# A change to a kernel

A Trainium2 kernel in raw Bass. Each change is traced through the code before it is run; then its result is given, and at the end why.

## The inputs

From the reference program:

~~~python
kernel_name = 'mk_flamingo_gated_d2_seqx_r8_3d45a7'
~~~

The reference program's inputs, by name, type and shape:

~~~text
x: float32 [8, 128, 512]
ctx_4096: float32 [8, 128, 512]
mask_1x1xSxS2_ff0: float32 [1, 1, 128, 128]
g_xattn: float32 [2]
g_ffn: float32 [2]
L0_ffn_W_base: float32 [512, 512]
L0_ffn_b_base: float32 [512]
L0_ffn_W_gate: float32 [8, 512]
L0_ffn_A: float32 [8, 16, 512]
L0_ffn_B: float32 [8, 512, 16]
L1_xattn_Wq: float32 [4096, 512]
L1_xattn_Wk: float32 [1024, 512]
L1_xattn_Wv: float32 [1024, 512]
L1_xattn_Wo: float32 [512, 4096]
L1_xattn_q_norm_w: float32 [128]
L1_xattn_k_norm_w: float32 [128]
L1_ffn_lora_A: float32 [8, 16, 512]
L1_ffn_lora_B: float32 [8, 512, 16]
L1_ffn_W: float32 [512, 512]
L1_ffn_bias: float32 [512]
L1_ffn_lora_weights: float32 [8]
~~~

## The kernel

This version passes the check below. Parts that the changes do not touch are left out, as marked.

~~~python
from contextlib import ExitStack
import concourse.bass as bass
from concourse import mybir
F32 = mybir.dt.float32
F32R = mybir.dt.float32r
ALU = mybir.AluOpType
ACT = mybir.ActivationFunctionType
AX = mybir.AxisListType
P = 128
B = 8
D = 512
CH = D // P
G = 8
HG = 4
E = 8
# ... lines 16 to 21 stand in the diff
(K_FWD, V_RE, V_IM, W_RE, W_IM, C_INV1, C_INV2, O_INV1, O_INV2, IDENT) = range(10)
N_DFT = 10
def need(eng, sem, value, hold=False):
    if isinstance(value, int) and value <= 0:
        return
    eng.wait_ge(sem, value)
    if hold and not isinstance(value, int):
        eng.nop(nofuse=True)
def cols(start, n):
    return slice(start, start + n) if isinstance(start, int) else bass.ds(start, n)
def flamingo_kernel(nc, x, ctx_n, ctx_t, mask, gates, dft_d, wbase_d, wag_d, bb_d, bcat_d,
# ... lines 33 to 42 stand in the diff
            return top.enter_context(nc.semaphore(name))
        def sb(name, shape, dt=F32):
            return top.enter_context(nc.sbuf_tensor(name, shape, dt))
        pair = [top.enter_context(nc.psum_tensor(f"pair{i}", [P, 1024], F32)) for i in range(4)]
        bank = [pair[i // 2][:, i % 2 * 512:(i % 2 + 1) * 512] for i in range(8)]
        with ExitStack() as first:
            def early(name, shape):
                return first.enter_context(nc.sbuf_tensor(name, shape, F32))
# ... lines 51 to 55 left out
            wbase = early("wbase", [P, CH, D])
            bcat, bb = early("bcat", [P, D]), early("bb", [P, D])
# ... lines 58 to 64 stand in the diff
        wkv_hi1, wkv_lo1 = sb("wkv_hi1", [P, CH * 2 * P], F32R), sb("wkv_lo1", [P, CH * 2 * P], F32R)
# ... lines 66 to 72 stand in the diff
        wq_hi = [(wq_hi0, wq_hi1)[i // CH][:, i % CH, :] for i in range(2 * CH)]
        wq_lo = [(wq_lo0, wq_lo1)[i // CH][:, i % CH, :] for i in range(2 * CH)]
        xres = sb("xres", [P, B * D])
        nT_hi = sb("nT_hi", [P, CH, B * P], F32R)
        nT_lo = sb("nT_lo", [P, CH, B * P], F32R)
        cT_hi = sb("cT_hi", [P, CH, B * P], F32R)
        cT_lo = sb("cT_lo", [P, CH, B * P], F32R)
        gate = sb("gate", [P, 4])
        ident = sb("ident", [P, P])
# ... lines 82 to 104 stand in the diff
        d_mv = sb("d_mv", [P, 2, 2])
        d_rstd = sb("d_rstd", [P, 2])
        w1 = wq_raw
        lA, lBc = wkv_raw[:, 0:D], wkv_raw[:, D:2 * D]
        bg = wo_raw[:, 0, :]
        n3 = (wo_raw[:, 1, :], wo_raw[:, 2, :], wo_raw[:, 3, :])
        y = (wkv_raw[:, 0:D], wkv_raw[:, D:2 * D])
# ... lines 112 to 123 stand in the diff
        wsum = sb("wsum", [P, CH])
# ... lines 125 to 141 left out
        n2 = sb("n2", [P, D])
# ... lines 143 to 160 stand in the diff
        ld_c = [sem(f"a_ctx_loaded{i}") for i in range(2)]
# ... lines 162 to 168 left out
        ident_done = sem("a_ident")
# ... lines 170 to 177 left out
        picked = sem("a_lag_steps")
# ... lines 179 to 184 left out
        w_fwd = sem("a_lag_weights_transformed")
# ... lines 186 to 198 left out
        hw_copied = sem("a_hw_copied")
# ... lines 200 to 206 left out
        g_copied = sem("a_g_copied")
# ... lines 208 to 211 left out
        ld_wq = [sem(f"c_wq_loaded{c}") for c in range(CH)]
        ld_wo = [sem(f"c_wo_loaded{h}") for h in range(HG)]
        ld_wkv = sem("c_wkv_loaded")
        ld_mask = sem("c_mask_loaded")
        ld_norm = [sem("c_q_norm_loaded"), sem("c_k_norm_loaded")]
        wq_h = sem("c_wq_high")
        wq_l = sem("c_wq_low")
        wkv_h = sem("c_wkv_high")
        wkv_l = sem("c_wkv_low")
        wqk_done = sem("c_wqk")
        wo_h = sem("c_wo_high")
# ... lines 223 to 238 stand in the diff
        maxed = sem("c_max")
        p_l = sem("c_p_low")
# ... lines 241 to 248 stand in the diff
        qk_eps = sem("c_qk_eps")
        qk_root = sem("c_qk_root")
        ld_d = [sem(f"d_loaded{i}") for i in range(5)]
        coefd = sem("d_coef")
        folded = sem("d_folded")
        we_sum = sem("d_weight_sum")
# ... lines 255 to 260 left out
        turned = sem("d_turned")
# ... lines 262 to 266 left out
        PICK = 4
# ... lines 268 to 274 left out
        def on(n):
            return 0 <= n < N
        def batch(n, first):
            return n - first if 0 <= n - first < B else None
        def chunk(n, first):
            return n - first if 0 <= n - first < CH else None
        def turning(n):
            return batch(n, TURN) or None
        def at(n):
            return slice(n % B * P, (n % B + 1) * P)
# ... lines 285 to 290 stand in the diff
# ... lines 291 to 316 left out
                sp.dma_start(wkv_raw[:], wkv_d[0]).then_inc(ld_wkv, 16)
                for c in range(CH):
# ... lines 319 to 325 stand in the diff
                    load_turned_ctx(b - 1)
                load_turned_ctx(B - 1)
# ... lines 328 to 350 stand in the diff
                        sp.wait_ge(stored[b % 2], 16 * (b // 2))
                    sp.dma_start(out[b], y[b % 2]).then_inc(stored[b % 2], 16)
# ... lines 353 to 355 left out
            def _(pool):
# ... lines 357 to 377 left out
                def low_turned_ctx(b):
                    here = slice(b * P, (b + 1) * P)
                    pool.wait_ge(ct_hi, b + 1)
                    pool.tensor_tensor(cT_lo[:, :, here], ctxt[:], cT_hi[:, :, here].bitcast(F32),
                                       ALU.subtract).then_inc(ct_lo, 1)
# ... lines 383 to 389 stand in the diff
                        pool.wait_ge(bias_gated, 1)
                    pool.wait_ge(h_norm, b + 1)
                    pool.tensor_tensor(xb(b), xb(b), bb[:], ALU.add).then_inc(h_bias, 1)
# ... lines 393 to 416 left out
                def low_wo(g, h):
                    pool.wait_ge(wo_h, HG * g + h + 1)
                    if g == 0 and h == 0:
                        pool.wait_ge(w_norm, B)
                        pool.wait_ge(h_out, B)
                    pool.tensor_tensor(wo_lo[:, h, :], wo_raw[:, h, :], wo_hi[:, h, :].bitcast(F32),
# ... lines 423 to 430 stand in the diff
                    pool.tensor_scalar(qkse[:], qkss[:], P * RMS_EPS, None, ALU.add).then_inc(qk_eps, 1)
# ... lines 432 to 457 left out
                def slot(n):
# ... lines 459 to 461 left out
                    if b is not None:
                        k = b % 2
                        pool.wait_ge(d_stats, 2 * b + 2)
                        pool.tensor_scalar(d_mv[:, k, 1:2], d_mv[:, k, 1:2], LN_EPS, None,
                                           ALU.add).then_inc(d_root, 1)
# ... lines 467 to 472 stand in the diff
                        for c in WQ_AT.get(n % B, ()):
                            low_wq(g + 1, c)
                    c = chunk(n, FOLD + 2)
                    if c is not None:
# ... lines 477 to 493 stand in the diff
                        pool.wait_ge(d_norm, b + 1)
                        pool.tensor_tensor(xb(b), xb(b), bg, ALU.add).then_inc(d_bias, 1)
# ... lines 496 to 509 left out
                low_rows(5)
                g_scale(6)
# ... lines 512 to 518 stand in the diff
            @block.scalar
            def _(act):
# ... lines 521 to 557 left out
                def copy_hw(b):
                    act.wait_ge(hw_trans, b + 1)
                    act.activation(hwT[:], h_bank[:, 0:P], ACT.Copy).then_inc(hw_copied, 1)
# ... lines 561 to 569 stand in the diff
# ... lines 570 to 579 left out
                def high_wo(g, h):
                    act.wait_ge(ld_wo[h], 16 * g + 16)
                    need(act, y_done, B * g)
                    if g == 0 and h == 0:
                        act.wait_ge(o_prod, 4 * B)
                    act.activation(wo_hi[:, h, :], wo_raw[:, h, :], ACT.Copy).then_inc(wo_h, 1)
                def high_out(n):
                    need(act, o_done, n + 1)
# ... lines 588 to 616 stand in the diff
                                   ACT.Copy).then_inc(t_h, 1)
# ... lines 618 to 656 left out
                def slot(n):
# ... lines 658 to 672 stand in the diff
                        for k in WQ_AT.get(b, ()):
                            high_wq(g + 1, k)
                    if c is not None:
# ... lines 676 to 691 stand in the diff
# ... lines 692 to 713 left out
# ... lines 714 to 732 stand in the diff
            def _(pe):
                def three_pass(out, l_hi, l_lo, r_hi, r_lo, start, stop):
                    pe.matmul(out, l_hi, r_hi, start=start, stop=False)
                    pe.matmul(out, l_hi, r_lo, start=False, stop=False)
                    return pe.matmul(out, l_lo, r_hi, start=False, stop=stop)
# ... lines 738 to 800 left out
                def turn_out(b):
# ... lines 802 to 807 left out
                    for c in range(CH):
                        t = pe.transpose(n2_bank(b)[:, c * P:(c + 1) * P], n2[:, c * P:(c + 1) * P],
# ... lines 810 to 862 stand in the diff
                    if n % B == 0:
# ... lines 864 to 894 stand in the diff
                        w = slice(h * P, (h + 1) * P)
                        t = three_pass(y_bank, oT_hi[:, w], oT_lo[:, w], wo_hi[:, h, :], wo_lo[:, h, :],
                                       h == 0, h == HG - 1)
                    t.then_inc(y_done, 1)
                def probs_v(n):
                    need(pe, p_h, n + 1)
                    need(pe, p_l, n + 1)
                    need(pe, o_h, n)
                    need(pe, o_l, n)
                    if n == 0:
                        pe.wait_ge(h_added, B)
                    three_pass(o_bank, v_hi[:, n % RING, :], v_lo[:, n % RING, :],
                               pT_hi[:], pT_lo[:], True, True).then_inc(o_done, 1)
                def fold(c, n):
# ... lines 909 to 919 stand in the diff
# ... lines 920 to 922 left out
                    t.then_inc(turned, 1)
# ... lines 924 to 934 stand in the diff
# ... lines 935 to 940 left out
                def a_slot(b):
# ... lines 942 to 973 left out
# ... lines 974 to 1003 stand in the diff
                        feed_forward(batch(n, FEED))
# ... lines 1005 to 1034 left out
                base_products(6, (2, 3))
# ... lines 1036 to 1053 stand in the diff
                def statistics(b, stat, mv, done, root):
# ... lines 1055 to 1147 left out
                def add_out(n):
                    b = n % B
                    need(dve, y_done, n + 1)
# ... lines 1151 to 1157 stand in the diff
                            dve.wait_ge(d_norm, b - 1)
                        dve.bn_stats(d_stat[:, k, :], xb(b)).then_inc(d_stats, 1)
                        dve.wait_ge(d_stats, 2 * b + 1)
                        dve.bn_aggr(d_mv[:, k, :], d_stat[:, k, :]).then_inc(d_stats, 1)
# ... lines 1162 to 1176 stand in the diff
                def reciprocals(n):
                    need(dve, exped, n + 1)
                    need(dve, normed, n)
                    dve.reciprocal(erec[:], esum[:]).then_inc(recip, 1)
                def sum_squares(n):
# ... lines 1182 to 1203 stand in the diff
# ... lines 1204 to 1226 left out
                def a_slot(b):
# ... lines 1228 to 1247 left out
                        f_last(b + 2)
# ... lines 1249 to 1286 stand in the diff
                        dve.wait_ge(ld_d[1], 16)
                        dve.wait_ge(ld_d[2], 16)
                        dve.tensor_scalar(coef[:], lw[:], 2.0, None, ALU.mult).then_inc(coefd, 1)
                        dve.wait_ge(coefd, 1)
                        dve.tensor_scalar(lBc, lBc, coef[:], None, ALU.mult).then_inc(coefd, 1)
                    if batch(n, FEED + 1) is not None:
                        add_batch(batch(n, FEED + 1))
                    if batch(n, NORM) is not None:
                        norm_batch(batch(n, NORM))
                    if turning(n):
# ... lines 1297 to 1313 left out
                dve.tensor_scalar(wqk[:], wqk[:], norm_w[:, 1:2], None, ALU.mult).then_inc(wqk_done, 1)
                sum_squares(0)
# ... lines 1316 to 1337 stand in the diff
# ... lines 1338 to 1352 left out
    return np.ascontiguousarray(np.stack(m, axis=1).astype(np.float32))
def kernel(**inputs):
# ... lines 1355 to 1362 left out
    laid = {
# ... lines 1364 to 1370 stand in the diff
        "wag": np.concatenate([chunked(a["L0_ffn_A"].reshape(ER, D)), chunked(a["L0_ffn_W_gate"])], axis=2),
# ... lines 1372 to 1398 left out
~~~

## The check

Each version is built for the chip and then run in the instruction-level simulator with its race detector on. The run must end, and the outputs must be finite and agree with the reference within bounds. A version can fail by a data race, a semaphore race, a deadlock, NaN or inf, wrong values, a read of memory that it has not written, or a refusal by the build. The simulator fills memory that was never written with NaN and refuses most reads of bytes that still belong to an earlier tile.

## Change 1, to the kernel above

~~~diff
--- before.py
+++ after.py
@@ -16,6 +16,7 @@
 R = 16
 ER = E * R
 TOPK = 9
+BL = P // 32
 NEG = -(2.0 ** 127)
 LN_EPS = 1e-5
 RMS_EPS = 1e-5
@@ -33,10 +34,10 @@
                     wq_d, wkv_d, wo_d, qn_d, kn_d, lA_d, lB_d, lw_d, w1_d, b1_d, out):
     N = G * B
     RING = 4
-    WKV_AT = 0
-    WQ_AT = {2: (0,), 3: (1,), 4: (2,), 5: (3,)}
+    WKV_AT, WO_AT = 0, 3
+    WQ_AT = {1: (0,), 2: (1,), 4: (2,), 5: (3,)}
     FOLD = N - B
-    STAT, NORM, TURN, FEED = N - B + 3, N - B + 4, N - B + 5, N - B + 6
+    STAT, NORM, TURN, FEED = N - B + 4, N - B + 5, N - B + 6, N - B + 7
     CLOSING = N - 2
     with ExitStack() as top:
         def sem(name):
@@ -58,7 +59,7 @@
             wlagn, wT = early("wlagn", [P, CH, P]), early("wT", [P, D])
             nx, ctxt = early("nx", [P, D]), early("ctxt", [P, CH, P])
             ctxn = early("ctxn", [P, 2, D])
-            n1, spare = early("n1", [P, D]), early("spare", [P, D])
+            n1, n2T = early("n1", [P, D]), early("n2T", [P, D])
         wo_raw = sb("wo_raw", [P, HG, D])
         wo_hi = sb("wo_hi", [P, HG, D], F32R)
         wo_lo = sb("wo_lo", [P, HG, D], F32R)
@@ -66,7 +67,7 @@
         wq_hi1, wq_lo1 = sb("wq_hi1", [P, CH, D], F32R), sb("wq_lo1", [P, CH, D], F32R)
         pT_hi, pT_lo = sb("pT_hi", [P, HG * P], F32R), sb("pT_lo", [P, HG * P], F32R)
         oT_hi, oT_lo = sb("oT_hi", [P, HG * P], F32R), sb("oT_lo", [P, HG * P], F32R)
-        score, probn = sb("score", [P, HG, P]), sb("probn", [P, HG, P])
+        score, p_blocks = sb("score", [P, BL, P]), sb("p_blocks", [P, HG * P])
         wkv_hi = [sb("wkv_hi0", [P, CH * 2 * P], F32R), wkv_hi1]
         wkv_lo = [sb("wkv_lo0", [P, CH * 2 * P], F32R), wkv_lo1]
         wq_hi0, wq_lo0 = sb("wq_hi0", [P, CH, D], F32R), sb("wq_lo0", [P, CH, D], F32R)
@@ -82,23 +83,22 @@
         neghalf = sb("neghalf", [P, 8])
         wq_raw = sb("wq_raw", [P, CH, D])
         wkv_raw = sb("wkv_raw", [P, CH * 2 * P])
-        maskt = sb("maskt", [P, P])
         norm_w = sb("norm_w", [P, 2])
         qksq = sb("qksq", [P, HG + 1, P])
         qkss = sb("qkss", [P, HG + 1])
         qkse = sb("qkse", [P, HG + 1])
         qkr = sb("qkr", [P, HG + 1])
         qkn = sb("qkn", [P, HG + 1, P])
-        qT_hi = sb("qT_hi", [P, HG * P], F32R)
-        qT_lo = sb("qT_lo", [P, HG * P], F32R)
-        kT = sb("kT", [P, 2, P], F32R)
+        qk_blocks = sb("qk_blocks", [P, (HG + 1) * P])
+        qkT = [sb(f"qkT{i}", [P, BL, HG + 1, P // BL]) for i in range(2)]
+        kT = sb("kT", [P, P])
         v_hi = sb("v_hi", [P, RING, P], F32R)
         v_lo = sb("v_lo", [P, RING, P], F32R)
-        prob = sb("prob", [P, HG, P])
+        prob = sb("prob", [P, BL, P])
         wqk = sb("wqk", [P, 1])
-        nmax = sb("nmax", [P, HG])
-        esum = sb("esum", [P, HG])
-        erec = sb("erec", [P, HG])
+        nmax = sb("nmax", [P, BL])
+        esum = sb("esum", [P, BL])
+        erec = sb("erec", [P, BL])
         lw = sb("lw", [P, 1])
         coef = sb("coef", [P, 1])
         d_stat = sb("d_stat", [P, 2, 6])
@@ -112,12 +112,15 @@
         we_hi, we_lo = cT_hi[:, :, 0:D], cT_lo[:, :, 0:D]
         tT_hi, tT_lo = nT_hi, nT_lo
         dft = sb("dft", [P, N_DFT, P])
-        wag = sb("wag", [P, CH, ER + E])
+        maskt = dft[:, 0:BL, :]
+        with ExitStack() as routing:
+            wag = routing.enter_context(nc.sbuf_tensor("wag", [P, CH, ER + E], F32))
+        pTf = sb("pTf", [P, HG * P])
+        sb("beside_pTf", [P, CH * (ER + E) - HG * P])
         gates_in = sb("gates_in", [P, 4])
         f_stat = sb("f_stat", [P, 6])
         f_mv = sb("f_mv", [P, 2])
         f_sc = sb("f_sc", [P, 2])
-        n2T = sb("n2T", [P, D])
         top8 = sb("top8", [P, CH, 8])
         ninth = sb("ninth", [P, CH, 8])
         ntop = sb("ntop", [P, CH])
@@ -143,18 +146,33 @@
         wr_bank, wi_bank, k_banks, corr_bank = bank[0], bank[1], (bank[3], bank[2]), bank[4]
         h_bank, base_bank, route_bank = bank[5], bank[6], bank[7]
         eg = route_bank[:, ER + 2 * E:ER + 3 * E]
+        def turned_rows(b):
+            return n2T[:] if b < B - 1 else dft[:, W_IM:W_IM + CH, :].rearrange("p m t -> p (m t)")
         def q_spectrum(b):
             return base_bank if b == 1 else corr_bank
         def n2_bank(b):
             return wi_bank if b < B - 1 else route_bank
-        s_bank = pair[0][:].rearrange("p (h i t) -> p h i t", h=HG, i=2)
-        q_bank = bank[2]
-        kv_bank = pair[1][:, HG * P:(HG + 2) * P]
-        qk_bank = pair[1][:, 0:(HG + 1) * P].rearrange("p (h t) -> p h t", h=HG + 1)
-        v_bank = pair[1][:, (HG + 1) * P:(HG + 2) * P]
-        kt_bank = pair[1][:, (HG + 2) * P:(HG + 3) * P]
-        qt_bank, pt_bank, o_bank, y_bank = bank[4:8]
-        t_bank, f_banks = bank[2], (bank[3], bank[4])
+        s_bank = bank[0].rearrange("p (i t) -> p i t", i=BL)
+        o_bank, y_bank = bank[6], bank[7]
+        def buf(n):
+            return 1 + (n % 2 if n >= 3 else 0)
+        def last_in_buf(n):
+            return n if n < 3 else (0 if n == 3 else n - 1)
+        def q_bank(n):
+            return bank[2 * buf(n)]
+        def kv_bank(n):
+            return pair[buf(n)][:, HG * P:(HG + 2) * P]
+        def qk_bank(n):
+            return pair[buf(n)][:, 0:(HG + 1) * P].rearrange("p (h t) -> p h t", h=HG + 1)
+        def v_bank(n):
+            return pair[buf(n)][:, (HG + 1) * P:(HG + 2) * P]
+        def queries(n, i):
+            return qkT[n % 2][:, i, 0:HG, :].rearrange("p h y -> p (h y)")
+        qk_dram = [nc.dram_tensor(f"qk_scratch{i}", (BL, P // BL, BL, (HG + 1) * P // BL), F32, kind="Internal").ap()
+                   for i in range(2)]
+        p_dram = [nc.dram_tensor(f"p_scratch{i}", (BL, P // BL, BL, HG * P // BL), F32, kind="Internal").ap()
+                  for i in range(2)]
+        t_bank, fold_bank, f_banks = bank[1], bank[1], (bank[2], bank[3])
         ld_g = sem("a_gates_loaded")
         CUTS = (0, 1, 3, B)
         ld_x = [sem(f"a_x_loaded{i}") for i in range(3)]
@@ -223,16 +241,19 @@
         wo_l = sem("c_wo_low")
         s_done = sem("c_scores")
         qkv_done = sem("c_qkv")
-        qk_turned = sem("c_qk_turned")
-        pt_done = sem("c_probs_turned")
+        qk_turned = sem("c_qk_blocks_turned")
+        p_turned = sem("c_prob_blocks_turned")
+        qk_out = [sem(f"c_qk_blocks_written{i}") for i in range(2)]
+        p_out = [sem(f"c_prob_blocks_written{i}") for i in range(2)]
+        qk_in = [sem(f"c_qk_exchanged{i}") for i in range(2)]
+        p_in = [sem(f"c_probs_exchanged{i}") for i in range(2)]
         o_done = sem("c_o")
         y_done = sem("c_y")
         o_h = sem("c_o_high")
         p_h = sem("c_p_high")
         exped = sem("c_exp")
         qk_sq = sem("c_qk_squared")
-        q_h = sem("c_q_high")
-        k_h = sem("c_k_high")
+        k_h = sem("c_keys_scaled")
         v_h = sem("c_v_high")
         y_add = sem("c_y_added")
         masked = sem("c_scores_masked")
@@ -241,8 +262,6 @@
         o_l = sem("c_o_low")
         recip = sem("c_sum_reciprocal")
         qk_ss = sem("c_qk_squares_summed")
-        q_l = sem("c_q_low")
-        k_l = sem("c_k_low")
         v_l = sem("c_v_low")
         qk_nat = sem("c_qk_normed")
         normed = sem("c_probs_normed")
@@ -285,6 +304,8 @@
         def slots(slot):
             for n in range(1, FEED + B + 1):
                 slot(n)
+        def landed(n):
+            return 16 * (n // 2 + 1)
         with nc.Block() as block:
             @block.sync
             def _(sp):
@@ -319,7 +340,6 @@
                     sp.dma_start(wq_raw[:, c, :], wq_d[c]).then_inc(ld_wq[c], 16)
                 sp.dma_start(norm_w[:, 0:1], qn_d[:]).then_inc(ld_norm[0], 16)
                 sp.dma_start(norm_w[:, 1:2], kn_d[:]).then_inc(ld_norm[1], 16)
-                sp.dma_start(maskt[:], mask[:]).then_inc(ld_mask, 16)
                 for b in range(3, B):
                     if b > 3:
                         load_ctx(b)
@@ -328,23 +348,72 @@
                 sp.wait_ge(corr, B)
                 for h in range(HG):
                     sp.dma_start(wo_raw[:, h, :], wo_d[h]).then_inc(ld_wo[h], 16)
-                for g in range(1, G):
+                def load_wkv(g):
                     sp.wait_ge(wkv_l, 2 * g)
                     sp.dma_start(wkv_raw[:], wkv_d[g]).then_inc(ld_wkv, 16)
-                    for c in range(CH):
-                        sp.wait_ge(wq_l, CH * (g - 1) + c + 1)
-                        sp.dma_start(wq_raw[:, c, :], wq_d[CH * g + c]).then_inc(ld_wq[c], 16)
-                    for h in range(HG):
-                        sp.wait_ge(wo_l, HG * (g - 1) + h + 1)
-                        sp.dma_start(wo_raw[:, h, :], wo_d[HG * g + h]).then_inc(ld_wo[h], 16)
-                sp.dma_start(lw[:], lw_d[:]).then_inc(ld_d[2], 16)
-                sp.wait_ge(wkv_l, 2 * G)
-                sp.dma_start(lA, lA_d[:]).then_inc(ld_d[0], 16)
-                sp.dma_start(lBc, lB_d[:]).then_inc(ld_d[1], 16)
-                sp.wait_ge(wq_l, CH * G)
-                sp.dma_start(w1[:], w1_d[:]).then_inc(ld_d[3], 16)
-                sp.wait_ge(wo_l, HG * G)
-                sp.dma_start(bg, b1_d[:]).then_inc(ld_d[4], 16)
+                def load_wq(g, c):
+                    sp.wait_ge(wq_l, CH * (g - 1) + c + 1)
+                    sp.dma_start(wq_raw[:, c, :], wq_d[CH * g + c]).then_inc(ld_wq[c], 16)
+                def load_wo(g, h):
+                    sp.wait_ge(wo_l, HG * (g - 1) + h + 1)
+                    sp.dma_start(wo_raw[:, h, :], wo_d[HG * g + h]).then_inc(ld_wo[h], 16)
+                def write_blocks(n, tile, dram, turned, read, done):
+                    sp.wait_ge(turned, n + 1)
+                    if n >= 2:
+                        sp.wait_ge(read[n % 2], landed(n - 2))
+                    q = P // BL
+                    for i in range(BL):
+                        sp.dma_start(dram[n % 2][:, :, i, :].rearrange("j z r -> z j r"),
+                                     tile[i * q:(i + 1) * q, :].rearrange("z (j r) -> z j r", j=BL)).then_inc(
+                                         done[n % 2], 16)
+                def write_qk(n):
+                    write_blocks(n, qk_blocks, qk_dram, qk_turned, qk_in, qk_out)
+                def write_probs(n):
+                    write_blocks(n, p_blocks, p_dram, p_turned, p_in, p_out)
+                def read_qk(n):
+                    sp.wait_ge(qk_out[n % 2], BL * landed(n))
+                    need(sp, s_done, n - 1)
+                    sp.dma_start(qkT[n % 2][:].rearrange("p i h y -> p (i h y)"),
+                                 qk_dram[n % 2].rearrange("j z i r -> (j z) (i r)")).then_inc(qk_in[n % 2], 16)
+                def read_probs(n):
+                    sp.wait_ge(p_out[n % 2], BL * landed(n))
+                    need(sp, p_h, n)
+                    need(sp, p_l, n)
+                    sp.dma_start(pTf[:], p_dram[n % 2].rearrange("j z h r -> (j z) (h r)")).then_inc(p_in[n % 2], 16)
+                load_wkv(1)
+                for c in range(CH):
+                    load_wq(1, c)
+                sp.wait_ge(w_fwd, 2 * B)
+                sp.dma_start(maskt, mask[:]).then_inc(ld_mask, 16)
+                for n in range(-1, N + 1):
+                    g, b = n // B, n % B
+                    if on(n + 1):
+                        write_qk(n + 1)
+                    if on(n - 1):
+                        write_probs(n - 1)
+                    if on(n + 1):
+                        read_qk(n + 1)
+                    if on(n - 1):
+                        read_probs(n - 1)
+                    if n > 0 and g + 2 < G:
+                        if b == WKV_AT + 1:
+                            load_wkv(g + 2)
+                        for c in WQ_AT.get(b - 1, ()):
+                            load_wq(g + 2, c)
+                    if n > 0 and g + 1 < G and b == WO_AT + 1:
+                        for h in range(HG):
+                            load_wo(g + 1, h)
+                    if n == (G - 2) * B + WKV_AT + 1:
+                        sp.dma_start(lw[:], lw_d[:]).then_inc(ld_d[2], 16)
+                        sp.wait_ge(wkv_l, 2 * G)
+                        sp.dma_start(lA, lA_d[:]).then_inc(ld_d[0], 16)
+                        sp.dma_start(lBc, lB_d[:]).then_inc(ld_d[1], 16)
+                    if n == (G - 2) * B + 6:
+                        sp.wait_ge(wq_l, CH * G)
+                        sp.dma_start(w1[:], w1_d[:]).then_inc(ld_d[3], 16)
+                    if n == (G - 1) * B + WO_AT + 1:
+                        sp.wait_ge(wo_l, HG * G)
+                        sp.dma_start(bg, b1_d[:]).then_inc(ld_d[4], 16)
                 for b in range(B):
                     sp.wait_ge(ysum, b + 1)
                     if b >= 2:
@@ -383,7 +452,7 @@
                 def low_rows(b):
                     here = slice(b * P, (b + 1) * P)
                     pool.wait_ge(g_hi, b + 1)
-                    pool.tensor_tensor(nT_lo[:, :, here], n2T[:].rearrange("p (c t) -> p c t", c=CH),
+                    pool.tensor_tensor(nT_lo[:, :, here], turned_rows(b).rearrange("p (c t) -> p c t", c=CH),
                                        nT_hi[:, :, here].bitcast(F32), ALU.subtract).then_inc(g_lo, 1)
                 def add_bias(b):
                     if b == 0:
@@ -423,8 +492,7 @@
                                        ALU.subtract).then_inc(wo_l, 1)
                 def norm_probs(n):
                     need(pool, recip, n + 1)
-                    need(pool, pt_done, n)
-                    pool.tensor_tensor(probn[:], prob[:], erec[:].unsqueeze(2).broadcast_to([P, HG, P]),
+                    pool.tensor_tensor(prob[:], prob[:], erec[:].unsqueeze(2).broadcast_to([P, BL, P]),
                                        ALU.mult).then_inc(normed, 1)
                 def inverse_norms(n):
                     need(pool, qk_ss, n + 1)
@@ -467,6 +535,8 @@
                         pool.wait_ge(d_root, 2 * b + 1)
                         pool.tensor_tensor(d_rstd[:, k:k + 1], d_mv[:, k, 1:2], neghalf[:, 0:1],
                                            ALU.pow).then_inc(d_root, 1)
+                    if on(n - 1):
+                        norm_probs(n - 1)
                     if following and n % B == WKV_AT:
                         low_wkv(g + 1)
                     if following:
@@ -477,17 +547,15 @@
                         pool.wait_ge(we_h, c + 1)
                         pool.tensor_tensor(we_lo[:, c, :], w1[:, c, :], we_hi[:, c, :].bitcast(F32),
                                            ALU.subtract).then_inc(we_l, 1)
-                    if on(n):
-                        norm_probs(n)
                     if n == 1:
                         g_scale(B - 1)
+                    if n == 2:
+                        low_rows(B - 1)
+                    if on(n) and n % B == WO_AT:
+                        for h in range(HG):
+                            low_wo(g, h)
                     if on(n + 2):
                         inverse_norms(n + 2)
-                    if n == 2:
-                        low_rows(B - 1)
-                    if on(n) and n % B == 1:
-                        for h in range(HG):
-                            low_wo(g, h)
                     b = batch(n, NORM)
                     if b is not None:
                         pool.wait_ge(coefd, 3)
@@ -512,7 +580,6 @@
                 add_bias(7)
                 inverse_norms(1)
                 low_rows(6)
-                norm_probs(0)
                 inverse_norms(2)
                 low_wkv(1)
                 slots(slot)
@@ -561,9 +628,9 @@
                 def high_rows(b):
                     act.wait_ge(g_trans, b + 1)
                     need(act, g_lo, b)
-                    act.activation(n2T[:], n2_bank(b), ACT.Copy).then_inc(g_copied, 1)
+                    act.activation(turned_rows(b), n2_bank(b), ACT.Copy).then_inc(g_copied, 1)
                     act.wait_ge(g_copied, b + 1)
-                    act.activation(nT_hi[:, :, b * P:(b + 1) * P], n2T[:].rearrange("p (c t) -> p c t", c=CH),
+                    act.activation(nT_hi[:, :, b * P:(b + 1) * P], turned_rows(b).rearrange("p (c t) -> p c t", c=CH),
                                    ACT.Copy).then_inc(g_hi, 1)
                 def high_wkv(g):
                     act.wait_ge(ld_wkv, 16 * g + 16)
@@ -588,29 +655,29 @@
                     need(act, y_done, n)
                     act.activation(oT_hi[:], o_bank, ACT.Copy).then_inc(o_h, 1)
                 def high_probs(n):
-                    need(act, pt_done, n + 1)
+                    act.wait_ge(p_in[n % 2], landed(n))
                     need(act, o_done, n)
-                    act.activation(pT_hi[:], pt_bank, ACT.Copy).then_inc(p_h, 1)
+                    act.activation(pT_hi[:], pTf[:], ACT.Copy).then_inc(p_h, 1)
                 def exponents(n):
                     need(act, maxed, n + 1)
-                    need(act, normed, n)
-                    for h in range(HG):
-                        t = act.activation(prob[:, h, :], score[:, h, :], ACT.Exp, bias=nmax[:, h:h + 1],
-                                           accum_out=esum[:, h:h + 1])
+                    need(act, p_turned, n)
+                    for i in range(BL):
+                        t = act.activation(prob[:, i, :], score[:, i, :], ACT.Exp, bias=nmax[:, i:i + 1],
+                                           accum_out=esum[:, i:i + 1])
                     t.then_inc(exped, 1)
                 def squares(n):
                     need(act, qkv_done, n + 1)
                     need(act, qk_ss, n)
-                    act.activation(qksq[:], qk_bank, ACT.Square).then_inc(qk_sq, 1)
-                def high_qk(n):
-                    need(act, qk_turned, n + 1)
+                    act.activation(qksq[:], qk_bank(n), ACT.Square).then_inc(qk_sq, 1)
+                def scale_keys(n):
+                    act.wait_ge(qk_in[n % 2], landed(n))
                     need(act, s_done, n)
-                    act.activation(kT[:, 0, :], kt_bank, ACT.Copy, scale=wqk[:]).then_inc(k_h, 1)
-                    act.activation(qT_hi[:], qt_bank, ACT.Copy).then_inc(q_h, 1)
+                    act.activation(kT[:].rearrange("p (i y) -> p i y", i=BL), qkT[n % 2][:, :, HG, :], ACT.Copy,
+                                   scale=wqk[:]).then_inc(k_h, 1)
                 def high_v(n):
                     need(act, qkv_done, n + 1)
                     need(act, o_done, n - 3)
-                    act.activation(v_hi[:, n % RING, :], v_bank, ACT.Copy).then_inc(v_h, 1)
+                    act.activation(v_hi[:, n % RING, :], v_bank(n), ACT.Copy).then_inc(v_h, 1)
                 def high_batch(b):
                     act.wait_ge(turned, b + 1)
                     act.activation(tT_hi[:, :, b * P:(b + 1) * P], t_bank.rearrange("p (c t) -> p c t", c=CH),
@@ -658,15 +725,12 @@
                     g, b, c = n // B, n % B, chunk(n, FOLD + 2)
                     following = on(n) and on(n + B)
                     if on(n - 2):
-                        high_out(n - 2)
-                    if on(n - 1):
-                        high_probs(n - 1)
-                    if on(n + 1):
-                        high_qk(n + 1)
-                    if n == 2:
-                        high_rows(B - 1)
-                    if n == CLOSING:
-                        high_batch(0)
+                        high_probs(n - 2)
+                    if on(n):
+                        scale_keys(n)
+                    if on(n) and b == WO_AT:
+                        for h in range(HG):
+                            high_wo(g, h)
                     if following and b == WKV_AT:
                         high_wkv(g + 1)
                     if following:
@@ -676,16 +740,19 @@
                         act.wait_ge(we_sum, c + 1)
                         act.wait_ge(qkv_done, N - 4)
                         act.activation(we_hi[:, c, :], w1[:, c, :], ACT.Copy).then_inc(we_h, 1)
-                    if on(n):
-                        exponents(n)
+                    if n == 2:
+                        high_rows(B - 1)
+                    if n == CLOSING:
+                        high_batch(0)
                     if on(n + 2):
                         squares(n + 2)
                         high_v(n + 2)
+                    if on(n - 2):
+                        high_out(n - 2)
+                    if on(n):
+                        exponents(n)
                     if n == 1:
                         normalise(n2[:], B - 1, g_sc, g_root, g_norm)
-                    if on(n) and b == 1:
-                        for h in range(HG):
-                            high_wo(g, h)
                     if turning(n):
                         high_batch(turning(n))
                 normalise(nx[:], 0, f_sc, f_root, f_norm)
@@ -714,19 +781,18 @@
                 high_rows(5)
                 copy_hw(6)
                 normalise(n1[:], 7, h_sc, h_root, h_norm)
-                act.wait_ge(wqk_done, 2)
-                high_qk(0)
                 copy_rows(7)
                 normalise(n2[:], 6, g_sc, g_root, g_norm)
                 squares(1)
                 high_v(1)
                 high_rows(6)
                 route_exponents(7)
-                high_qk(1)
-                exponents(0)
                 copy_hw(7)
+                act.wait_ge(wqk_done, 2)
+                scale_keys(0)
                 squares(2)
                 high_v(2)
+                exponents(0)
                 high_wkv(1)
                 slots(slot)
             @block.tensor
@@ -810,53 +876,41 @@
                                          dft[:, IDENT, :])
                     t.then_inc(g_trans, 1)
                 def scores(n):
-                    need(pe, q_h, n + 1)
-                    need(pe, q_l, n + 1)
+                    pe.wait_ge(qk_in[n % 2], landed(n))
                     need(pe, k_h, n + 1)
-                    need(pe, k_l, n + 1)
-                    need(pe, masked, 2 * n)
+                    need(pe, masked, n)
                     if n == 0:
                         pe.wait_ge(f_added, B)
                         pe.wait_ge(o_prod, 4 * B)
-                        pe.wait_ge(g_copied, B - 1)
-                    for h in range(HG):
-                        w = slice(h * P, (h + 1) * P)
-                        pe.matmul(s_bank[:, h, :, :].rearrange("p i t -> p (i t)"), qT_hi[:, w],
-                                  kT[:].rearrange("p i t -> p (i t)"), start=True, stop=True, skip_group_check=True)
-                        t = pe.matmul(s_bank[:, h, 0, :], qT_lo[:, w], kT[:, 0, :], start=False, stop=True,
+                    for i in range(BL):
+                        t = pe.matmul(s_bank[:, i, :], queries(n, i), kT[:], start=True, stop=True,
                                       skip_group_check=True)
                     t.then_inc(s_done, 1)
-                def turn_probs(n):
-                    need(pe, normed, n + 1)
-                    need(pe, p_h, n)
-                    need(pe, p_l, n)
-                    if n == 0:
-                        pe.wait_ge(hw_copied, B)
-                    for h in range(HG):
-                        t = pe.transpose(pt_bank[:, h * P:(h + 1) * P], probn[:, h, :], ident[:])
-                    t.then_inc(pt_done, 1)
                 def project_q(n, chunks):
                     g, even, here = n // B, n // B % 2, at(n)
-                    need(pe, qk_nat, n)
+                    need(pe, qk_nat, last_in_buf(n))
                     if n == 0:
                         pe.wait_ge(k_copied, 5 * B)
+                    if n == 3:
+                        pe.wait_ge(picked, PICK * B - 1)
                     if n < B:
                         pe.wait_ge(g_hi, n + 1)
                         pe.wait_ge(g_lo, n + 1)
                     for c in chunks:
                         if n % B == 0:
                             pe.wait_ge(wq_l, CH * g + c + 1)
-                        t = three_pass(q_bank, nT_hi[:, c, here], nT_lo[:, c, here],
+                        t = three_pass(q_bank(n), nT_hi[:, c, here], nT_lo[:, c, here],
                                        wq_hi[even * CH + c], wq_lo[even * CH + c], c == 0, c == CH - 1)
                     return t
                 def project_kv(n):
                     g, even, here = n // B, n // B % 2, at(n)
-                    need(pe, qk_nat, n)
-                    need(pe, v_h, n)
-                    need(pe, v_l, n)
-                    need(pe, k_l, n)
+                    need(pe, qk_nat, last_in_buf(n))
+                    need(pe, v_h, last_in_buf(n))
+                    need(pe, v_l, last_in_buf(n))
                     if n == 0:
                         pe.wait_ge(k_copied, 5 * B)
+                    if n == 3:
+                        pe.wait_ge(hw_copied, B)
                     if n < B:
                         pe.wait_ge(ct_hi, n + 1)
                         pe.wait_ge(ct_lo, n + 1)
@@ -864,31 +918,18 @@
                         pe.wait_ge(wkv_l, 2 * g + 2)
                     for c in range(CH):
                         w = slice(c * 2 * P, (c + 1) * 2 * P)
-                        t = three_pass(kv_bank, cT_hi[:, c, here], cT_lo[:, c, here],
+                        t = three_pass(kv_bank(n), cT_hi[:, c, here], cT_lo[:, c, here],
                                        wkv_hi[even][:, w], wkv_lo[even][:, w], c == 0, c == CH - 1)
                     return t
                 def project_qkv(n):
                     project_q(n, range(CH))
                     project_kv(n).then_inc(qkv_done, 1)
-                def turn_qk(n):
-                    need(pe, qk_nat, n + 1)
-                    need(pe, q_l, n)
-                    need(pe, k_l, n)
-                    if n == 0:
-                        pe.wait_ge(ident_done, 1)
-                        pe.wait_ge(picked, PICK * B - 1)
-                    for h in range(HG):
-                        pe.transpose(qt_bank[:, h * P:(h + 1) * P], qkn[:, h, :], ident[:])
-                    pe.transpose(kt_bank, qkn[:, HG, :], ident[:]).then_inc(qk_turned, 1)
                 def project_out(n):
                     need(pe, o_h, n + 1)
                     need(pe, o_l, n + 1)
                     need(pe, y_add, n)
                     if n == 0:
                         pe.wait_ge(g_copied, B)
-                    c = chunk(n + 2, FOLD)
-                    if c is not None:
-                        pe.wait_ge(we_sum, c + 1)
                     for h in range(HG):
                         if n % B == 0:
                             pe.wait_ge(wo_l, HG * (n // B) + h + 1)
@@ -909,11 +950,11 @@
                     if c == 0:
                         pe.wait_ge(ld_d[0], 16)
                         pe.wait_ge(coefd, 2)
-                    pe.wait_ge(y_add, n - 2)
-                    pe.matmul(y_bank, lA[:, c * P:(c + 1) * P], lBc, start=True, stop=True).then_inc(folded, 1)
+                    need(pe, we_sum, c)
+                    pe.matmul(fold_bank, lA[:, c * P:(c + 1) * P], lBc, start=True, stop=True).then_inc(folded, 1)
                 def turn_batch(b):
                     if b == 0:
-                        pe.wait_ge(qk_nat, N)
+                        pe.wait_ge(we_sum, CH)
                     pe.wait_ge(d_norm, b + 1)
                     if b >= 1:
                         pe.wait_ge(t_h, b)
@@ -924,11 +965,9 @@
                 def feed_forward(b):
                     if b == 0:
                         pe.wait_ge(we_l, CH)
+                        pe.wait_ge(qk_nat, N)
                         pe.wait_ge(v_h, N)
                         pe.wait_ge(v_l, N)
-                        pe.wait_ge(k_l, N)
-                    if b == 1:
-                        pe.wait_ge(q_l, N)
                     pe.wait_ge(t_h, b + 1)
                     pe.wait_ge(t_l, b + 1)
                     if b >= 2:
@@ -974,30 +1013,23 @@
                     if has(b + 2):
                         ctx_transform(b + 2, 2)
                 def slot(n):
-                    late = n % B == 2
-                    if on(n):
-                        scores(n)
-                    if on(n - 1):
-                        turn_probs(n - 1)
                     if n == 1:
                         base_products(B - 1, (2, 3))
                         routed_product(B - 1)
                     if n == 2:
                         turn_out(B - 1)
+                    if on(n + 2):
+                        project_qkv(n + 2)
+                    if on(n):
+                        scores(n)
                     if chunk(n, FOLD) is not None:
                         fold(chunk(n, FOLD), n)
-                    if on(n + 1):
-                        turn_qk(n + 1)
                     if n == CLOSING:
                         turn_batch(0)
-                    if on(n + 2):
-                        project_qkv(n + 2)
-                    if on(n - 2) and not late:
-                        project_out(n - 2)
-                    if on(n - 1):
-                        probs_v(n - 1)
-                    if on(n - 2) and late:
-                        project_out(n - 2)
+                    if on(n - 2):
+                        probs_v(n - 2)
+                    if on(n - 3):
+                        project_out(n - 3)
                     if turning(n):
                         turn_batch(turning(n))
                     if batch(n, FEED) is not None:
@@ -1036,18 +1068,16 @@
                 turn_hw(6)
                 inverse(7)
                 routed_product(6)
-                turn_qk(0)
                 project_q(1, range(CH))
                 turn_rows(7)
                 project_kv(1).then_inc(qkv_done, 1)
                 router(7)
                 turn_out(6)
                 base_products(7, (0, 1))
-                scores(0)
-                turn_qk(1)
                 project_q(2, range(CH))
                 turn_hw(7)
                 project_kv(2).then_inc(qkv_done, 1)
+                scores(0)
                 slots(slot)
             @block.vector
             def _(dve):
@@ -1151,7 +1181,7 @@
                     need(dve, y_add, n)
                     dve.scalar_tensor_tensor(xb(b), y_bank, gate[:, 2:3], xb(b),
                                              ALU.mult, ALU.add).then_inc(y_add, 1)
-                    if batch(n + 3, STAT) is not None:
+                    if batch(n + 4, STAT) is not None:
                         k = b % 2
                         dve.wait_ge(y_add, n + 1)
                         if b >= 2:
@@ -1162,15 +1192,19 @@
                 def mask_and_max(n):
                     need(dve, s_done, n + 1)
                     need(dve, exped, n)
-                    dve.tensor_tensor(score[:], s_bank[:, :, 1, :], maskt[:].unsqueeze(1).broadcast_to([P, HG, P]),
+                    dve.tensor_tensor(score[:], s_bank, maskt,
                                       ALU.add).then_inc(masked, 1)
-                    need(dve, masked, 2 * n + 1)
-                    dve.tensor_tensor(score[:], s_bank[:, :, 0, :], score[:], ALU.add).then_inc(masked, 1)
-                    need(dve, masked, 2 * n + 2)
+                    need(dve, masked, n + 1)
                     dve.tensor_reduce(nmax[:], score[:], AX.X, ALU.max, negate=True).then_inc(maxed, 1)
                 def low_probs(n):
                     need(dve, p_h, n + 1)
-                    dve.tensor_tensor(pT_lo[:], pt_bank, pT_hi[:].bitcast(F32), ALU.subtract).then_inc(p_l, 1)
+                    dve.tensor_tensor(pT_lo[:], pTf[:], pT_hi[:].bitcast(F32), ALU.subtract).then_inc(p_l, 1)
+                def turn_probs(n):
+                    need(dve, normed, n + 1)
+                    if n > 0:
+                        dve.wait_ge(p_out[(n - 1) % 2], BL * landed(n - 1))
+                    dve.transpose(p_blocks[:].rearrange("p (j i y) -> p i j y", j=BL, i=BL),
+                                  prob[:].rearrange("p i (j z) -> p i j z", j=BL)).then_inc(p_turned, 1)
                 def low_out(n):
                     need(dve, o_h, n + 1)
                     dve.tensor_tensor(oT_lo[:], o_bank, oT_hi[:].bitcast(F32), ALU.subtract).then_inc(o_l, 1)
@@ -1182,22 +1216,21 @@
                     need(dve, qk_sq, n + 1)
                     need(dve, qk_eps, n)
                     dve.tensor_reduce(qkss[:], qksq[:], AX.X, ALU.add).then_inc(qk_ss, 1)
-                def low_q(n):
-                    need(dve, q_h, n + 1)
-                    dve.tensor_tensor(qT_lo[:], qt_bank, qT_hi[:].bitcast(F32), ALU.subtract).then_inc(q_l, 1)
-                def low_k(n):
-                    need(dve, k_h, n + 1)
-                    dve.scalar_tensor_tensor(kT[:, 1, :], kt_bank, wqk[:], kT[:, 0, :].bitcast(F32),
-                                             ALU.mult, ALU.subtract).then_inc(k_l, 1)
                 def low_v(n):
                     need(dve, v_h, n + 1)
-                    dve.tensor_tensor(v_lo[:, n % RING, :], v_bank, v_hi[:, n % RING, :].bitcast(F32),
+                    dve.tensor_tensor(v_lo[:, n % RING, :], v_bank(n), v_hi[:, n % RING, :].bitcast(F32),
                                       ALU.subtract).then_inc(v_l, 1)
                 def scale_qk(n):
                     need(dve, qk_root, n + 1)
                     need(dve, qk_turned, n)
-                    dve.tensor_tensor(qkn[:], qk_bank, qkr[:].unsqueeze(2).broadcast_to([P, HG + 1, P]),
+                    dve.tensor_tensor(qkn[:], qk_bank(n), qkr[:].unsqueeze(2).broadcast_to([P, HG + 1, P]),
                                       ALU.mult).then_inc(qk_nat, 1)
+                def turn_qk(n):
+                    need(dve, qk_nat, n + 1)
+                    if n > 0:
+                        dve.wait_ge(qk_out[(n - 1) % 2], BL * landed(n - 1))
+                    dve.transpose(qk_blocks[:].rearrange("p (j h y) -> p h j y", j=BL, h=HG + 1),
+                                  qkn[:].rearrange("p h (j z) -> p h j z", j=BL)).then_inc(qk_turned, 1)
                 def add_batch(b):
                     dve.wait_ge(mm, b + 1)
                     dve.wait_ge(d_bias, b + 1)
@@ -1249,38 +1282,35 @@
                     if has(b - 1):
                         route_last(b - 1)
                 def slot(n):
-                    c, late, closing = chunk(n, FOLD), n % B == 2, n >= CLOSING
+                    c = chunk(n, FOLD)
+                    if on(n - 1):
+                        reciprocals(n - 1)
+                    if on(n + 1):
+                        turn_qk(n + 1)
+                    if on(n - 4):
+                        add_out(n - 4)
+                    if on(n - 1):
+                        turn_probs(n - 1)
+                    if on(n - 2):
+                        low_probs(n - 2)
                     if on(n - 3):
-                        add_out(n - 3)
-                    if closing and on(n - 2):
-                        low_out(n - 2)
-                    if on(n):
-                        mask_and_max(n)
-                    if on(n + 1):
-                        low_k(n + 1)
-                    if on(n - 2) and not late and not closing:
-                        low_out(n - 2)
-                    if on(n - 1):
-                        low_probs(n - 1)
-                    if on(n + 1):
-                        low_q(n + 1)
+                        low_out(n - 3)
                     if n == 1:
                         add_routed(B - 1)
                     if n == CLOSING:
                         low_batch(0)
-                    if on(n - 2) and late and not closing:
-                        low_out(n - 2)
                     if c is not None:
                         dve.wait_ge(ld_d[3], 16)
                         dve.wait_ge(folded, c + 1)
-                        dve.tensor_tensor(w1[:, c, :], y_bank, w1[:, c, :], ALU.add).then_inc(we_sum, 1)
+                        dve.tensor_tensor(w1[:, c, :], fold_bank, w1[:, c, :], ALU.add).then_inc(we_sum, 1)
                     if c == CH - 1:
                         dve.wait_ge(ld_d[4], 16)
                         dve.tensor_scalar(bg, bg, gate[:, 3:4], None, ALU.mult).then_inc(coefd, 1)
-                    if on(n):
-                        reciprocals(n)
                     if on(n + 2):
                         sum_squares(n + 2)
+                    if on(n):
+                        mask_and_max(n)
+                    if on(n + 2):
                         low_v(n + 2)
                         scale_qk(n + 2)
                     if n == FOLD - 1:
@@ -1316,22 +1346,18 @@
                 low_v(0)
                 route(6)
                 scale_qk(0)
+                turn_qk(0)
                 add_lagged(7)
                 add_routed(6)
-                dve.wait_ge(wqk_done, 2)
-                low_k(0)
-                low_q(0)
                 sum_squares(1)
                 low_v(1)
                 route_first(7)
                 scale_qk(1)
                 route_last(7)
+                turn_qk(1)
+                sum_squares(2)
                 dve.wait_ge(ld_mask, 16)
                 mask_and_max(0)
-                low_k(1)
-                low_q(1)
-                reciprocals(0)
-                sum_squares(2)
                 low_v(2)
                 scale_qk(2)
                 slots(slot)
@@ -1364,7 +1390,8 @@
         "x": a["x"],
         "ctx_n": a["ctx_4096"],
         "ctx_t": a["ctx_4096"].reshape(B, P, CH, P).transpose(0, 3, 2, 1).reshape(B, P, D),
-        "mask": a["mask_1x1xSxS2_ff0"].reshape(P, P),
+        "mask": np.broadcast_to(a["mask_1x1xSxS2_ff0"].reshape(1, BL, P // BL, P),
+                                (HG, BL, P // BL, P)).transpose(0, 2, 1, 3).reshape(P, BL, P),
         "gates": np.broadcast_to(np.stack([a["g_xattn"][0], a["g_ffn"][0], a["g_xattn"][1], a["g_ffn"][1]]), (P, 4)),
         "dft": dft_constants(),
         "wbase": chunked(a["L0_ffn_W_base"]),
~~~

### Trace

1. Hunks in order.
- Constants: adds `BL = 4`. `WO_AT = 3`, `WQ_AT = {1,2,4,5}`, and STAT/NORM/TURN/FEED one slot later (N = 64, FOLD = 56).
- Buffers: `spare` becomes `n2T`. `p_blocks`, `qk_blocks`, `qkT[2]` and an fp32 `kT` are added. `maskt` becomes an alias of `dft[:, 0:4, :]`, and `pTf` takes the place of `wag`.
- PSUM: `s_bank` is bank 0, `t_bank`/`fold_bank` bank 1, projections pair 1 or 2 by `buf(n)`, `o_bank` bank 6, `y_bank` bank 7. DRAM scratch is double buffered.
- Semaphores: `p_turned`, `qk_out`, `p_out`, `qk_in`, `p_in` are new. `q_h`, `q_l`, `k_l` and `pt_done` go.
- SP: one loop `for n in range(-1, N + 1)` interleaves scratch writes and reads with the weight loads and the tail loads `ld_d[0..4]`.
- Pool, Act, PE, DVE: slots reordered. PE turns of q, k and probs become 32×32 DVE transposes plus DMA.
- Host: mask laid out as [P, BL, P].

2. Layout of the exchange. `qkn[i*32+y, h, j*32+z]` goes through the block transpose to `qk_blocks[i*32+z, (j h y)]`. SP writes row block i to `dram[j, z, i, r]`, r = (h y), 160 long. The read "(j z) (i r)" gives `qkT[j*32+z, i, h, y]`: feature on the partition, token i*32+y. `queries(n, i)` is [P, 128], column h*32+y. The score is therefore partition (h, y), block i, key t. The host mask (HG, 32, BL, P) reshaped to (P, BL, P) matches that. The values agree.

3. Layout of the probabilities. `prob[h*32+y, i, j*32+z]` becomes `p_blocks[h*32+z, (j i y)]`, then `dram[j, z, h, (i y)]`, then `pTf[j*32+z, h*128 + i*32+y]`. That is key on partition, head and token on columns, as `probs_v` takes it. The VectorE page gives the DVE transpose as independent 32×32 blocks, so the cross-block move left to the DMA is the right one.

4. Scratch semaphores. Four writes add 64 to `qk_out[n%2]`; the reader waits `BL * landed(n)` = 64*(n//2+1). For n = 0 that is 64, for n = 2 it is 128. Could a partial count satisfy it? `write_blocks(n)` first waits `read[n%2] >= landed(n-2)`, so only one generation of increments is in flight on each semaphore, and the full total is awaited. The DMA page's rule that only the full count means landed is kept.

5. Reuse of tiles. `turn_qk(n)` waits `qk_out` for n-1 before rewriting `qk_blocks`. `read_qk(n)` waits `s_done >= n-1`, so scores(n-2), and through `k_h` also scale_keys(n-2), are finished with `qkT[n%2]`. `read_probs(n)` waits `p_h` and `p_l` at n before `pTf` is rewritten. Each of these is closed by a printed wait.

6. PSUM reuse. Projections n = 0, 1, 2 use pair 1; n = 3 uses pair 2; n = 4 pair 1. `last_in_buf(4)` = 3, so qk_nat >= 3 covers n = 2, the last user of pair 1; `last_in_buf(5)` = 4 covers n = 3. For n = 3 the count is 0, and the waits on `picked` and `hw_copied` stand for the older users. `fold_bank` at c waits `we_sum >= c`, and `turn_batch(0)` waits `we_sum >= CH`. These hold.

7. Alias `maskt`. SP waits `w_fwd >= 2 * B` and then writes dft 0..3. Whether every reader of constants 0 to 3 is behind that count lies in lines left out. `turned_rows(7)` covers dft 4..7, with IDENT = 9 outside it. Nothing printed contradicts these.

8. SP is now in-order between recurring scratch traffic and weight loads, so each load is checked against the slot that needs it. In SP iteration n, `write_qk(n + 1)` waits `qk_turned >= n + 2`. DVE supplies that with `turn_qk(n + 1)` in slot n: prologue turns 0 and 1, slot 1 turns 2. So SP iteration n cannot pass its first wait before DVE is inside slot n. Any load placed in iteration n can therefore be awaited by DVE only after `turn_qk` of slot n.

9. First trips. n = 1: `load_wkv(2)` waits wkv_l >= 4, supplied by `low_wkv(1)` in the prologue. n = 2: `load_wq(2, 0)` waits wq_l >= 5, supplied by `low_wq(1, 0)` in pool slot 1. n = 4: `load_wo(1, h)` waits wo_l >= h + 1, from pool slot 3, and its data is used at slot 11. All are loaded in time.

10. Tail loads. `lw`, `lA`, `lBc` at n = 6*8 + 0 + 1 = 49: wkv_l >= 16 comes from pool slot 48, and DVE first awaits these at `n == FOLD - 1` = 55. Safe. `w1` at n = 54: wq_l >= 32 comes from pool slot 53, and DVE awaits ld_d[3] at slot 56. Safe.

11. `bg` at `n == (G - 1) * B + WO_AT + 1` = 7*8 + 3 + 1 = 60. Who awaits `ld_d[4]`? DVE: `if c == CH - 1: dve.wait_ge(ld_d[4], 16)` with `c = chunk(n, FOLD)` = n - 56, so c = 3 at slot 59. That is one slot before the load's iteration.

12. Can SP reach the `bg` load without DVE slot 60? Iteration 60 begins with `write_qk(61)`, on(61) being true, and `sp.wait_ge(turned, n + 1)` is qk_turned >= 62. After DVE slot 59's own `turn_qk(60)` the count is 61 (items 0 to 60). The 62nd increment is `turn_qk(61)` in slot 60, which DVE issues only after slot 59's `wait_ge(ld_d[4], 16)`. `write_probs(59)` in the same iteration likewise needs p_turned >= 60, from `turn_probs(59)` in DVE slot 60. So SP waits for DVE slot 60, and DVE in slot 59 waits for SP.

13. Could another DMA raise `ld_d[4]`? The only printed increment is `sp.dma_start(bg, b1_d[:]).then_inc(ld_d[4], 16)`; the removed SP tail had the old one. Could the queue reorder? SP's waits are on the issuing sequencer before the DMA, and the PSUM page calls the VectorE queue strict FIFO. The cycle stands on every schedule. The old SP code had no wait on a DVE turn ahead of `bg`, so the loop is what closes the cycle.

14. Weighing. Steps 2 to 10 close on printed waits, except the left-out readers of dft in step 7, which remain only possible. The cycle in steps 11 to 13 is certain: DVE slot 59 on `ld_d[4]`, SP iteration 60 on `qk_turned` 62. PE, Act and Pool then starve behind DVE, and the run is expected to stop there, late in the last group. The forecast is a deadlock.

Verdict before the run: it deadlocks (chance of passing: 4 in 100).

### Result

The version deadlocked.

~~~text
DeadlockException: Deadlock detected!
simulate(): machine quiescent with 7 timeline(s) still parked — deadlock:
  Core 0: SP waits for DVE, DVE waits for SP.
  Core 0: SP is stuck at I-1369 (EventSemaphore, just before kernel.py:366): c_qk_blocks_turned (Sem181) is 61 and must be >= 62. DVE I-11117 (StreamTranspose, kernel.py:1232) would add 1, but comes 12 instructions after I-11098, where DVE is stuck; 2 more instructions would add to it.
  Core 0: DVE is stuck at I-11098 (TensorScalarPtr, kernel.py:1308): d_loaded4 (Sem215) is 0 and must be >= 16. SP I-1388 (DMACopy, kernel.py:416) would add 16, but comes 14 instructions after I-1369, where SP is stuck.
  Core 0: PL is stuck at I-2325 (TensorScalarPtr, kernel.py:499): c_qk_squares_summed (Sem205) is 61 and must be >= 62. DVE I-11101 (TensorReduce, kernel.py:1218) would add 1, but comes 2 instructions after I-11098, where DVE is stuck; 2 more instructions would add to it.
  Core 0: ACT is stuck at I-4215 (EventSemaphore, just before kernel.py:665): c_max (Sem201) is 59 and must be >= 60. DVE I-11106 (TensorReduce, kernel.py:1198) would add 1, but comes 5 instructions after I-11098, where DVE is stuck; 4 more instructions would add to it.
  Core 0: PE is stuck at I-8399 (EventSemaphore, just before kernel.py:886): c_keys_scaled (Sem197) is 60 and must be >= 61. ACT I-4225 (Activation, kernel.py:675) would add 1, but comes 8 instructions after I-4215, where ACT is stuck; 3 more instructions would add to it.
~~~

## Trying a fix

Steps 11 to 13 found this fault: SP is parked on `c_qk_blocks_turned`, 61 of 62, before the `bg` load, and DVE on `d_loaded4`, 0 of 16. The load belongs in iteration 59, whose `write_qk(60)` needs only 61, a count DVE reaches before its wait.

~~~diff
--- before.py
+++ after.py
@@ -412,5 +412,5 @@
                         sp.wait_ge(wq_l, CH * G)
                         sp.dma_start(w1[:], w1_d[:]).then_inc(ld_d[3], 16)
-                    if n == (G - 1) * B + WO_AT + 1:
+                    if n == (G - 1) * B + WO_AT:
                         sp.wait_ge(wo_l, HG * G)
                         sp.dma_start(bg, b1_d[:]).then_inc(ld_d[4], 16)
~~~

In iteration 59 SP needs `qk_turned` 61, `p_turned` 59 and `p_l` 58, all issued by DVE in slot 59 before its wait. The load's `wo_l` 32 comes from Pool slot 59, ahead of `inverse_norms(61)`, where the message shows Pool parked, so the wait can be met. `wo_l` still guards the buffer. The remaining risk is the feed-forward tail after slot 59, which has not yet run and rests partly on left-out lines. A pass is likely. Chance of passing: 85 in 100.

The patched version passed the check.

The run confirms that iteration 59 breaks the cycle and that the feed-forward tail, unseen until then, passes in the simulator; the patched version was not run on a chip. The patch cures the fault. SP now waits for `wo_l` in iteration 59, before the exchanges of iteration 60. Moving DVE's wait for `ld_d[4]` into slot 60, after `low_probs(58)`, would by the printed waits be another place; it was not run.

## Why change 1 failed

The rule comes from the code: each engine's stream meets its waits in its own order. Before the change, from its loop `for g in range(1, G)` on, SP's path to `bg` waited only on `wkv_l`, `wq_l` and `wo_l`, never on a DVE turn. The debugging page names unsatisfiable semaphore waits as a cause of hangs, so a chip would hang too (not run).

The trace in hindsight. The forecast of a deadlock was right, by the true cause; steps 11 and 12 decided it. Recounted, the tail loads at 49, 54 and 60, the 64 and 128 for `qk_out`, and the pair numbers of `buf(n)` hold.

Step 10 is wrong in one detail: DVE at slot 55 awaits only `ld_d[1]` and `ld_d[2]`, while `ld_d[0]`, for `lA`, is awaited by PE in `fold` at slot 56. The load in iteration 49 is still early enough. Step 14 is too broad where it lets steps 2 to 10 close on printed waits except in step 7: steps 2 and 3 argue from layouts, and the counts of `wkv_l` and `wq_l` in steps 9 and 10 come from `low_wkv` and `low_wq`, whose bodies are left out.

Step 7 rested on left-out readers of `dft`. The patched version keeps that alias and that wait, so the simulator raised nothing there; this does not prove the chip's behaviour. The repair leaves the layouts of steps 2 and 3, the waits of steps 4 to 7 and the loads of steps 9 and 10 as they were.

To carry over. When loads that stood alone on a queue are moved into a loop holding per-slot waits on another engine, compare each load's iteration, and the slot whose increments that iteration needs, with the slot in which the consumer first waits for the load. Where the two slots are the same, as in the patch, the order within the slot decides.
